# A change to a kernel

A Trainium2 kernel in Tile. Each change is traced through the code before it is run; then its result is given, and at the end why.

## The inputs

From the reference program:

~~~python
kernel_name = 'mk_xattn_seq_d1_seqx_r2_e184a8'
~~~

The reference program's inputs, by name, type and shape:

~~~text
x: float32 [2, 2048, 640]
ctx_2048: float32 [2, 154, 1024]
L0_xattn_Wq: float32 [640, 640]
L0_xattn_Wk: float32 [640, 1024]
L0_xattn_Wv: float32 [640, 1024]
L0_xattn_Wk_ip: float32 [640, 1024]
L0_xattn_Wv_ip: float32 [640, 1024]
L0_xattn_Wo: float32 [640, 640]
L0_xattn_bo: float32 [640]
~~~

## The kernel

This version passes the check below.

~~~python
from contextlib import ExitStack
import concourse.bass as bass
import concourse.tile as tile
from concourse import mybir
from concourse.bass import ds, ts
from concourse._compat import with_exitstack
F32 = mybir.dt.float32
AF = mybir.ActivationFunctionType
ALU = mybir.AluOpType
AX = mybir.AxisListType
B, S, C, CC, LT = 2, 2048, 640, 1024, 154
H, D, TEXT = 20, 32, 77
IP = LT - TEXT
@with_exitstack
def kernel_body(
    ctx: ExitStack,
    tc: tile.TileContext,
    xT: bass.AP,
    ctxT: bass.AP,
    WqT: bass.AP,
    WkT: bass.AP,
    WkipT: bass.AP,
    WvT: bass.AP,
    WvipT: bass.AP,
    WoT: bass.AP,
    bo: bass.AP,
    outT: bass.AP,
):
    nc = tc.nc
    P = 128
    NC = C // P
    NCC = CC // P
    G = P // D
    TB = 512
    NH = 2
    BLK = NH * TB
    NT = BLK // P
    NBLK = B * S // BLK
    GROUPS = ((0, 3), (3, 3), (6, 2))
    L = TEXT
    assert TEXT == IP
    NK = (2 * L + D - 1) // D
    LP = NK * D
    SCALE = 1.0 / float(D) ** 0.5
    NM = NBLK * NC
    NV = NBLK * NH * NC
    OPEN = 4
    LEAD = (2, 1)
    FETCH = 3
    const = ctx.enter_context(tc.tile_pool(name="const", bufs=1))
    qpool = ctx.enter_context(tc.tile_pool(name="qpool", bufs=5))
    small = ctx.enter_context(tc.tile_pool(name="small", bufs=4))
    opool = ctx.enter_context(tc.tile_pool(name="opool", bufs=2))
    rpool = ctx.enter_context(tc.tile_pool(name="rpool", bufs=4))
    psum = ctx.enter_context(tc.tile_pool(name="psum", bufs=1, space=bass.MemoryType.PSUM))
    banks = [psum.tile([P, TB], F32, name=f"bank_{n}") for n in range(2 * G)]
    LOW, HIGH = banks[:G], banks[G:]
    turn = []
    def turn_to(half, n=G):
        turn[:] = half[:1] if n == 1 else (half[: min(n, G) - 1] + half[-1:]) * 2
    def bank():
        return turn.pop(0)
    wq = const.tile([P, NC, C], F32, name="wq")
    bo_sb = const.tile([P, NC], F32, name="bo_sb")
    kT = const.tile([P, NC, B, 2, L], F32, name="kT")
    v4 = const.tile([P, NC, G, NK, D], F32, name="v4")
    xs = [const.tile([P, NC, BLK], F32, name=f"x_{n}") for n in range(2)]
    aTs = [const.tile([P, NC, BLK], F32, name=f"aT_{n}") for n in range(2)]
    tT = const.tile([P, NT, G, NK, D], F32, name="tT")
    wide = [const.tile([P, 3, G, LP], F32, name=f"pb3_{n}") for n in range(3)]
    narrow = const.tile([P, 2, G, LP], F32, name="pb2")
    for t in wide + [narrow]:
        nc.gpsimd.memset(t[:, :, :, 2 * L :], 0.0)
    vTs = [const.tile([P, B, LP], F32, name=f"vT_{n}") for n in range(2)]
    vS = const.tile([P, NC, B, LP], F32, name="vS")
    for t in vTs:
        nc.gpsimd.memset(t[:, :, 2 * L :], 0.0)
    wo_ct = const.tile([P, NC * C], F32, name="wo_ct")
    wo = wo_ct.rearrange("p (k o) -> p k o", k=NC)
    cT = wo_ct[:, : NCC * B * LT].rearrange("p (k b t l) -> p k b t l", k=NCC, b=B, t=2)
    wslots = [aTs[1][:, n, :].rearrange("p (k o) -> p k o", k=NCC) for n in range(NC)]
    ctx.enter_context(tc.manual_schedule())
    def block_of(m):
        j, c = divmod(m, NC)
        return j, c, j * BLK // S
    wlist = [
        (src, c) for c in range(NC) for src in (WkT, WkipT, WvT, WvipT)
    ]
    loaded = []
    def load_w():
        n = len(loaded)
        if n < len(wlist):
            src, c = wlist[n]
            w = wslots[n % len(wslots)]
            nc.sync.dma_start(
                out=w, in_=src[:, ts(c, P)].rearrange("(k p) o -> p k o", p=P)
            )
            loaded.append(w)
    def project_kv(n, t):
        out = bank()[:, : B * L].rearrange("p (b l) -> p b l", b=B)
        for k in range(NCC):
            nc.tensor.matmul(
                out, loaded[n][:, k, :], cT[:, k, :, t, :], start=(k == 0), stop=(k == NCC - 1)
            )
        load_w()
        return out
    def project_k(c, t):
        nc.scalar.copy(kT[:, c, :, t, :], project_kv(4 * c + t, t))
    def project_v(c, t):
        nc.scalar.copy(vTs[c % 2][:, :, ds(t * L, L)], project_kv(4 * c + 2 + t, t))
    def square_v(c):
        nc.vector.transpose(
            vS[:, c].rearrange("p b l -> p (b l)"),
            vTs[c % 2].rearrange("p b l -> p (b l)"),
        )
    def spread_v(c, b):
        for g in range(G):
            for r in range(G):
                nc.sync.dma_start(
                    out=v4[r * D : (r + 1) * D, c, g].rearrange("p k d -> p (k d)"),
                    in_=vS[g * D : (g + 1) * D, c, b],
                )
    slices = []
    def load_x():
        if slices:
            j, h, k = slices.pop(0)
            nc.sync.dma_start(
                out=xs[j % 2][:, k, ts(h, TB)], in_=xT[ts(k, P), ds(j * BLK + h * TB, TB)]
            )
    qTs = {}
    def queries(m, h):
        if m >= NM:
            return
        j, c, _ = block_of(m)
        pq = bank()
        for k in range(NC):
            nc.tensor.matmul(
                pq,
                wq[:, k, ts(c, P)],
                xs[j % 2][:, k, ts(h, TB)],
                start=(k == 0),
                stop=(k == NC - 1),
            )
        qT = qpool.tile([P, TB], F32, tag="qT", name=f"qT_{m}_{h}")
        nc.scalar.copy(qT, pq)
        qTs[(m, h)] = qT
    def pb_of(m, s):
        return narrow if s == 2 else wide[(2 * m + s) % 3]
    def keys_of(m, s):
        return pb_of(m, s)[:, :, :, : 2 * L]
    def rows_of(m, s):
        return keys_of(m, s).rearrange("p n g (t l) -> p (n g) t l", l=L)
    def scores(m, s, ps):
        _, c, b = block_of(m)
        first, n = GROUPS[s]
        for t in range(n):
            h, st = divmod(first + t, TB // P)
            for g in range(G):
                nc.tensor.matmul(
                    ps[g][:, ts(t, 2 * L)],
                    qTs[(m, h)][g * D : (g + 1) * D, ts(st, P)],
                    kT[g * D : (g + 1) * D, c, b].rearrange("p t l -> p (t l)"),
                    start=True,
                    stop=True,
                )
    def take(m, s, ps):
        n = GROUPS[s][1]
        for g in range(G):
            nc.scalar.copy(
                keys_of(m, s)[:, :, g], ps[g][:, : n * 2 * L].rearrange("p (n l) -> p n l", n=n)
            )
    def maxima(m, s):
        n = GROUPS[s][1] * G
        mx = small.tile([P, n, 2], F32, tag=f"mx{n}", name=f"mx_{m}_{s}")
        nc.vector.tensor_reduce(mx, rows_of(m, s), AX.X, ALU.max)
        nc.gpsimd.tensor_tensor(
            rows_of(m, s), rows_of(m, s), mx.unsqueeze(3).to_broadcast([P, n, 2, L]), ALU.subtract
        )
    def exponential(m, s):
        e = keys_of(m, s).rearrange("p n g l -> p (n g) l")
        nc.scalar.activation(e, e, AF.Exp, scale=SCALE)
    rdens = {}
    def sums(m, s):
        n = GROUPS[s][1] * G
        den = small.tile([P, n, 2], F32, tag=f"den{n}", name=f"den_{m}_{s}")
        nc.vector.tensor_reduce(den, rows_of(m, s), AX.X, ALU.add)
        rden = small.tile([P, n, 2], F32, tag=f"rden{n}", name=f"rden_{m}_{s}")
        nc.vector.reciprocal(rden, den)
        rdens[s] = rden
    def normalise(m, s):
        n = GROUPS[s][1] * G
        nc.gpsimd.tensor_tensor(
            rows_of(m, s), rows_of(m, s), rdens[s].unsqueeze(3).to_broadcast([P, n, 2, L]), ALU.mult
        )
    def soften(m, s):
        exponential(m, s)
        sums(m, s)
        normalise(m, s)
    def transpose(m, s):
        first, n = GROUPS[s]
        nc.vector.transpose(
            tT[:, first : first + n].rearrange("p n g k s -> p (n g k s)"),
            pb_of(m, s).rearrange("p n g l -> p (n g l)"),
        )
    def attend(m, pa):
        c = block_of(m)[1]
        for k in range(NK):
            for r in range(G):
                rows = slice(r * D, (r + 1) * D)
                for g in range(G):
                    nc.tensor.matmul(
                        pa[r][g * D : (g + 1) * D, : NT * D],
                        v4[rows, c, g, k, :],
                        tT[rows, :, g, k, :],
                        start=(k == 0),
                        stop=(k == NK - 1),
                    )
    def take_attention(m, pa):
        j, c, _ = block_of(m)
        rows = aTs[j % 2][:, c, :].rearrange("p (n r s) -> p r n s", n=NT, r=G)
        for r in range(G):
            nc.scalar.copy(rows[:, r], pa[r][:, : NT * D].rearrange("p (n s) -> p n s", n=NT))
    class Out:
        def __init__(self, v):
            self.v = v
            self.j, r = divmod(v, NH * NC)
            self.h, self.o = divmod(r, NC)
            self.tok = ds(self.j * BLK + self.h * TB, TB)
            self.res = self.po = None
            self.k = 0
        def fetch(self):
            if self.res is None:
                self.res = rpool.tile([P, TB], F32, tag="res", name=f"res_{self.v}")
                nc.sync.dma_start(out=self.res, in_=xT[ts(self.o, P), self.tok])
        def step(self):
            if self.po is None:
                self.po = bank()
            nc.tensor.matmul(
                self.po,
                wo[:, self.k, ts(self.o, P)],
                aTs[self.j % 2][:, self.k, ts(self.h, TB)],
                start=(self.k == 0),
                stop=(self.k == NC - 1),
            )
            self.k += 1
        def store(self):
            ot = opool.tile([P, TB], F32, tag="ot", name=f"ot_{self.v}")
            nc.vector.scalar_tensor_tensor(
                ot, self.po, bo_sb[:, self.o : self.o + 1], self.res, ALU.add, ALU.add
            )
            nc.sync.dma_start(out=outT[ts(self.o, P), self.tok], in_=ot)
    outs = [Out(v) for v in range(NV)]
    opened, finished = [], []
    attended = [0] * NBLK
    def fill(n, most=OPEN):
        while n > 0:
            o = next((o for o in opened if o.k < attended[o.j]), None)
            if o is None:
                v = len(finished) + len(opened)
                if v == NV or len(opened) == most or attended[outs[v].j] == 0:
                    return
                outs[v].fetch()
                opened.append(outs[v])
                continue
            o.step()
            n -= 1
            if o.k == NC:
                opened.remove(o)
                finished.append(o)
    stored = []
    def flush():
        for o in finished[len(stored) :]:
            o.store()
            stored.append(o)
            for o in outs[len(stored) : len(stored) + FETCH]:
                o.fetch()
    def load_wq(lo, hi):
        nc.sync.dma_start(
            out=wq[:, :, lo * P : hi * P],
            in_=WqT[:, lo * P : hi * P].rearrange("(k p) o -> p k o", p=P),
        )
    for k in range(NC):
        nc.scalar.dma_start(out=wq[:, k, :P], in_=WqT[ts(k, P), :P])
    for h in range(NH):
        for k in range(NC):
            nc.sync.dma_start(out=xs[0][:, k, ts(h, TB)], in_=xT[ts(k, P), ts(h, TB)])
    load_wq(1, 2)
    half = NCC // 2
    for k in (0, half):
        nc.sync.dma_start(
            out=wo_ct[:, ds(k * B * LT, half * B * LT)].rearrange("p (k n) -> p k n", k=half),
            in_=ctxT[ds(k * P, half * P), :].rearrange("(k p) n -> p k n", p=P),
        )
        load_w()
    load_wq(2, 3)
    load_w()
    load_w()
    load_w()
    load_wq(3, NC)
    nc.sync.dma_start(out=bo_sb, in_=bo.rearrange("(c p) -> p c", p=P))
    turn_to(HIGH)
    for m, h in ((0, 0), (0, 1), (1, 0)):
        queries(m, h)
    turn_to(HIGH, NH)
    for t in range(2):
        project_k(0, t)
    def plan(m):
        q = [lambda h=h: queries(m + LEAD[h], h) for h in range(NH)]
        out = lambda: fill(NC)
        if m < NC:
            v = [lambda t=t: project_v(m, t) for t in range(2)]
            k = [lambda t=t: project_k(m + 1, t) for t in range(2) if m + 1 < NC]
            return q[:1] + v, k + q[1:]
        if m == NM - 1:
            return [out], [out] + [lambda: fill(NC - 1)] * OPEN
        if m == NM - 2:
            return [out], [out, q[1]]
        if m % NC == 0:
            return q, [out] * 2
        return [out, q[0]], [out, q[1]]
    def is_late(m):
        return m in (NC, NM - 1) or (m > NC and m % NC == 1)
    for m in range(NM + 1):
        j, c, _ = block_of(m)
        new = m < NM
        old = m >= 1
        after1, after2 = plan(m) if new else ([], [])
        flush()
        if new:
            for g, half in ((0, LOW), (1, HIGH)):
                scores(m, g, half)
            for g, half in ((0, LOW), (1, HIGH)):
                take(m, g, half)
        turn_to(LOW, len(after1))
        ahead = len(after1)
        if ahead > 1 and 2 < m < NM - 2 and c > 0:
            ahead -= 1
        short = new and (len(after1) == 1 or m == 0)
        late = is_late(m)
        if old and not late:
            transpose(m - 1, 2)
        if new:
            maxima(m, 0)
        if late:
            transpose(m - 1, 1)
        if new and not short:
            maxima(m, 1)
        if late:
            transpose(m - 1, 2)
        if c == 1 and j + 1 < NBLK:
            slices.extend((j + 1, h, k) for h in range(NH) for k in range(NC))
        for work in after1[:ahead]:
            work()
            load_x()
        flush()
        if new:
            if short:
                maxima(m, 1)
            else:
                soften(m, 0)
        for work in after1[ahead:]:
            work()
            load_x()
        flush()
        if m < NC:
            square_v(m)
            spread_v(m, 0)
        if new:
            scores(m, 2, HIGH)
        if old:
            attend(m - 1, LOW)
        if new:
            take(m, 2, HIGH)
            maxima(m, 2)
            if short:
                soften(m, 0)
                if old:
                    take_attention(m - 1, LOW)
            soften(m, 1)
        if old:
            if not short:
                take_attention(m - 1, LOW)
            attended[(m - 1) // NC] += 1
            if (m - 1) // NC == NBLK // B - 1:
                spread_v((m - 1) % NC, 1)
        turn_to(HIGH, len(after2))
        if new:
            transpose(m, 0)
        for work in after2[:-1]:
            work()
            load_x()
        flush()
        if new:
            soften(m, 2)
        for work in after2[-1:]:
            work()
            load_x()
        if m >= NC and (c == 0 or m == NM - 2):
            flush()
        if new and not is_late(m + 1):
            transpose(m, 1)
        if m == NC - 1:
            nc.sync.dma_start(out=wo, in_=WoT.rearrange("(c p) o -> p c o", p=P))
    turn_to(LOW)
    while len(finished) < NV:
        fill(NC)
        flush()
_TOKENS = ("x", "ctx_2048")
_MATS = ("L0_xattn_Wq", "L0_xattn_Wk", "L0_xattn_Wk_ip", "L0_xattn_Wv", "L0_xattn_Wv_ip", "L0_xattn_Wo")
_INS = _TOKENS + _MATS + ("L0_xattn_bo",)
def kernel(**inputs):
    import numpy as _np
    import concourse.bacc as _bacc
    import concourse.tile as _tile
    from concourse import mybir as _mybir
    from concourse.bass_utils import run_bass_kernel_spmd as _run
    nc = _bacc.Bacc("TRN2", target_bir_lowering=False, num_devices=1)
    arrays, args = {}, []
    for name in _INS:
        a = _np.asarray(inputs[name])
        if name in _TOKENS:
            a = a.reshape(-1, a.shape[-1])
        if a.ndim == 2:
            a = a.T
        a = _np.ascontiguousarray(a)
        arrays[f"in_{name}_dram"] = a
        args.append(nc.dram_tensor(f"in_{name}_dram", a.shape, _mybir.dt.from_np(a.dtype), kind="ExternalInput").ap())
    args.append(nc.dram_tensor("out_0_dram", (C, B * S), _mybir.dt.float32, kind="ExternalOutput").ap())
    with _tile.TileContext(nc) as tc:
        kernel_body(tc, *args)
    r = _run(nc, [arrays], core_ids=[0])
    got = r.results[0]["out_0_dram"]
    return _np.ascontiguousarray(got.T).reshape(B, S, C)
~~~

## The check

Each version is built for the chip and then run in the instruction-level simulator with its race detector on. The run must end, and the outputs must be finite and agree with the reference within bounds. A version can fail by a data race, a semaphore race, a deadlock, NaN or inf, wrong values, a read of memory that it has not written, or a refusal by the build. The simulator fills memory that was never written with NaN and refuses most reads of bytes that still belong to an earlier tile. Tile gives a tile its slot at its first write; tiles of one tag take their slots in the order in which the code first writes them, while other ready work may be reordered; a deadlock over slots is found when the kernel is built. The race detector takes semaphore waits and drains, with what follows from them, as order. Queue order serves between TensorE's matmuls and transposes, except in the row-tile case below; on another engine it does not order a compute instruction's write after an earlier compute instruction's read, whatever the distance. It also counts as data races, when nothing orders them, two engines on one PSUM bank and 32-partition quadrant, reads included; two matmuls from different row tiles of one tiling mode into one bank and quadrant; and two Pool instructions in which different Q7 cores both read or both write the same 16 partitions, the cores being counted from each operand's start partition. A wait on an engine's compute instruction covers its earlier compute instructions. Most reads of SBUF or PSUM bytes last written under another tensor's name are refused, padding included.

## Change 1, to the kernel above

~~~diff
--- before.py
+++ after.py
@@ -102,10 +102,10 @@
             nc.tensor.matmul(
                 out, loaded[n][:, k, :], cT[:, k, :, t, :], start=(k == 0), stop=(k == NCC - 1)
             )
-        load_w()
         return out
     def project_k(c, t):
         nc.scalar.copy(kT[:, c, :, t, :], project_kv(4 * c + t, t))
+        load_w()
     def project_v(c, t):
         nc.scalar.copy(vTs[c % 2][:, :, ds(t * L, L)], project_kv(4 * c + 2 + t, t))
     def square_v(c):
@@ -120,6 +120,8 @@
                     out=v4[r * D : (r + 1) * D, c, g].rearrange("p k d -> p (k d)"),
                     in_=vS[g * D : (g + 1) * D, c, b],
                 )
+            if b == 0 and g < 2:
+                load_w()
     slices = []
     def load_x():
         if slices:
@@ -298,6 +300,10 @@
     load_w()
     load_wq(3, NC)
     nc.sync.dma_start(out=bo_sb, in_=bo.rearrange("(c p) -> p c", p=P))
+    warm = tT[:, 0].rearrange("p g k s -> p (g k s)")[:, :P]
+    nc.vector.memset(warm, 0.0)
+    for _ in range(7):
+        nc.tensor.matmul(LOW[0][:, :P], warm, warm, start=True, stop=True)
     turn_to(HIGH)
     for m, h in ((0, 0), (0, 1), (1, 0)):
         queries(m, h)
@@ -333,7 +339,7 @@
                 take(m, g, half)
         turn_to(LOW, len(after1))
         ahead = len(after1)
-        if ahead > 1 and 2 < m < NM - 2 and c > 0:
+        if ahead > 1 and 2 < m < NM - 2:
             ahead -= 1
         short = new and (len(after1) == 1 or m == 0)
         late = is_late(m)
@@ -347,11 +353,10 @@
             maxima(m, 1)
         if late:
             transpose(m - 1, 2)
-        if c == 1 and j + 1 < NBLK:
+        if m == 1 or (m > NC and c == 0 and j + 1 < NBLK):
             slices.extend((j + 1, h, k) for h in range(NH) for k in range(NC))
         for work in after1[:ahead]:
             work()
-            load_x()
         flush()
         if new:
             if short:
@@ -360,7 +365,6 @@
                 soften(m, 0)
         for work in after1[ahead:]:
             work()
-            load_x()
         flush()
         if m < NC:
             square_v(m)
@@ -400,6 +404,8 @@
         if new and not is_late(m + 1):
             transpose(m, 1)
         if m == NC - 1:
+            for o in outs[:FETCH]:
+                o.fetch()
             nc.sync.dma_start(out=wo, in_=WoT.rearrange("(c p) o -> p c o", p=P))
     turn_to(LOW)
     while len(finished) < NV:
~~~

### Trace

1. The hunks in order.
 - `project_kv` loses `load_w()`, and `project_k` gains it after its copy. This touches `loaded` and the five slots in `aTs[1]`.
 - `spread_v` gains two `load_w()` calls when b == 0.
 - New `warm` view of `tT[:, 0]`, a vector memset, and seven matmuls into `LOW[0]`.
 - `ahead` loses `c > 0`, which moves one query in blocks with c == 0.
 - The trigger that fills `slices` changes from `c == 1` to `m == 1 or (m > NC and c == 0 ...)`.
 - Both `load_x()` calls in the after1 loops go. Those in the after2 loops stay.
 - At m == 4, `outs[:FETCH]` are fetched (tag "res", bufs=4).

 Constants: NC=5, NCC=8, NBLK=4, NM=20, NV=40, BLK=1024, NT=8.

2. Weight slots. Does every `loaded[n]` exist, and is no slot overwritten before its use? The prologue calls `load_w()` five times: two in the loop over `(0, half)` and three after `load_wq(2, 3)`. So n = 0..4 fill slots 0..4. project_k(0,0) reads 0, then loads 5 into slot 0. project_k(0,1) reads 1, then loads 6 into slot 1. At m=0, project_v reads 2 and 3, and `spread_v(0, 0)` then loads 7 and 8 into slots 2 and 3. project_k(1,·) reads 4 and 5 and loads 9 and 10. At m=1, project_v reads 6 and 7 and the spread loads 11 and 12; project_k reads 8 and 9 and loads 13 and 14. The last, m=4, reads 18 and 19, which project_k(4,·) at m=3 and its neighbours already passed: by the end of m=3 all 20 are loaded. Each overwrite of slot n%5 comes after the reader of n in code, so Tile orders it.

3. Can those loads jam the sync queue? Load 7 sits behind spread DMAs that wait for `square_v(0)`, which waits for the scalar copies of project_v. Load 7's own slot is freed by project_v(0,0), earlier still on the tensor queue. No later instruction is needed, so no cycle forms. `spread_v(c, 1)` loads nothing because of `b == 0`.

4. Warm-up. Is the operand legal and written? `tT[:, 0]` has G·NK·D = 4·5·32 = 640 contiguous floats, and `[:, :P]` takes 128. `nc.vector.memset(warm, 0.0)` writes them under the name tT, before the matmuls read them. The product is 128×128 fp32, within one bank. `transpose(0, 0)` later writes `tT[:, 0:3]`, a tracked write after read.

5. Does the warm-up collide in `LOW[0]` with `scores(0, 0, LOW)`, which uses 32-row tiles? Scores need kT, whose scalar copy waits for project_k matmuls that are later on the tensor queue than the warm ones. The Trainium skill's page on TensorE says MATMULs start and complete in program order, and the check says a wait on an engine's compute instruction covers its earlier compute instructions. Closed; `start=True` there overwrites the zeros too.

6. `ahead` without `c > 0`. It bites at m = 5, 10, 15, where after1 is both queries. Now queries(m+1, 1) follows `soften(m, 0)`. Banks are still LOW[0] then LOW[3], read by the scalar copy before `attend(m - 1, LOW)` rewrites them. The order of qT allocations is unchanged: (m+2,0) and then (m+1,1). With five slots the second replaces (m-1,1), last read by scores(m-1,2). Nothing breaks.

7. x slices for block 1. Does the slower drain finish before the block's first readers? At m=1, `slices.extend` appends ten entries (1,h,k), h outermost, so entries 1–5 are h=0 and 6–10 are h=1. Only after2 pops now.
 - m=1: after2 = `k + q[1:]`, two project_k plus one query, so 3 pops.
 - m=2: 3 pops, total 6.
 - m=3: m+1=4 is below NC, so 3 pops, total 9.
 - m=4: `if m + 1 < NC` is false, k is empty, after2 = [queries(5, 1)].

 queries(5,0) runs in after1 of m=3, with 6 loaded; it needs entries 1–5, which are there.

8. queries(5,1) at m=4. The line is
 `for work in after2[-1:]: work(); load_x()`.
 `work()` comes first, with 9 slices loaded. It reads `xs[j % 2][:, k, ts(h, TB)]` = `xs[1][:, k, 512:1024]` for k = 0..4. Entry 10 is (1,1,4), popped only by the `load_x()` after the matmuls. Is there another writer of `xs[1][:, 4, 512:1024]`? The prologue writes only `xs[0]`, and `const` gives x_1 its own bytes with bufs=1. So the k=4 matmul reads memory that was never written, and the simulator holds NaN there. Tile can only place the later DMA behind this read, as a write after a read; it cannot turn the order round. This is fixed by program order on every schedule.

9. Later blocks. The trigger at m=5 needs `m > NC`, 5 > 5, false; m=10 has j=2 and appends block 3. Block 2 is therefore never loaded, and queries(10..14) read block 0's x in `xs[0]`: finite and wrong. For block 3, two pops per m from 10 to 14 leave queries(15,1) at m=14 with 9 slices, so its k=4 slice would be the stale one of block 1. Both come after the fault in step 8.

10. Early fetches. At m=4, res_0..res_2 take three of four "res" slots on first write. `fetch` returns early through `if self.res is None`, so `fill` does not reload them, and v=3 follows in order. The wo DMA after them waits for cT's readers, which ended with project_v(4,1). Harmless.

11. Weighing. The weight slots, warm-up, moved query and fetches hold. The x prefetch does not: the first fault met is at m=4, where queries(5,1) reads the never-written last 512 columns of `xs[1][:, 4]`, certain on every schedule. The cause is an unwritten read. The missing block 2 would give wrong values later. The forecast is a failure by a read of never-written memory.

Verdict before the run: it reads memory that it has not written, or goes out of bounds (chance of passing: 2 in 100).

### Result

The version read memory that it had not written, or went out of bounds.

~~~text
RuntimeError: Attempt to read data for sbuf tensor x_1_86 (id: 11) accessed memory that's uninitialized
~~~

## Trying a fix

Step 8 found it: x_1 in the message is `xs[1]`, whose tenth slice is popped only after `queries(5, 1)`. Step 9's missing block 2 and late last slice belong to it. A repair needs the pop before the last work and a trigger at m == NC.

~~~diff
--- before.py
+++ after.py
@@ -354,5 +354,5 @@
         if late:
             transpose(m - 1, 2)
-        if m == 1 or (m > NC and c == 0 and j + 1 < NBLK):
+        if m == 1 or (m >= NC and c == 0 and j + 1 < NBLK):
             slices.extend((j + 1, h, k) for h in range(NH) for k in range(NC))
         for work in after1[:ahead]:
@@ -398,6 +398,6 @@
             soften(m, 2)
         for work in after2[-1:]:
+            load_x()
             work()
-            load_x()
         if m >= NC and (c == 0 or m == NM - 2):
             flush()
~~~

Block 1 gets 3 + 3 + 3 + 1 slices at m = 1 to 4, the tenth before `queries(5, 1)`. Blocks 2 and 3 get two per m over five iterations: six before the h = 0 queries, ten before the h = 1 queries. Each buffer's old readers are already issued when its first new slice is popped. A race hidden behind the stop, in the moved query, remains the small risk. Chance of passing: 90 in 100.

The patched version passed the check.

The run confirms the patched version under the check: the unwritten read is gone, and blocks 2 and 3 receive their slices in time with outputs within bounds. It was not run on a chip. Neither hunk was tested alone. The patch cures the fault and gives up no part of the change; it issues the last pop's DMA ahead of the last work and lets the trigger fire at m == NC as well. Restoring `load_x()` in the `after1[ahead:]` loop was another place to supply the missing pop; it was not tried.

## Why change 1 failed

The deciding rule comes from the check: bytes never written may as a rule not be read. The code fixes the order, since Tile can only put a DMA written later behind the read. In the passing kernel the after1 pops protected these lines: the total stood at six after m=1 and at ten during m=2. A chip would be harmed too (not run): stale SBUF would enter block 1's queries and so the output.

The trace in hindsight. Step 8 decided it, on step 7's count of nine pops, which recounts correctly.

Step 6 has "the second replaces (m-1,1), last read by scores(m-1,2)". The qT order is (m,0), (m-1,1), (m+1,0), (m,1), (m+2,0), (m+1,1). `scores(m-1,2)` is written earlier, in iteration m-1, so the step's conclusion stands.

Step 9's second fault recounts: block 2 is never queued, and block 3 has nine pieces at `queries(15, 1)`. The failing run stopped before that fault, so its result does not show it. The patched version mends both, through `m >= NC` and the pop before the last work. It keeps the weight loads, the warm-up, the moved query and the early fetches as the change has them, and its pass bears out under the check that they hold.

To carry over. When a change removes or moves calls that drain a prefetch list, count the pops up to the first reader of each piece, including whether the pop stands before or after the reading call in the same loop body. Check also that the trigger fires for every block.
